# A deeper ring for gathered token rows in the expert phase, moved to another SBUF region, with a fixed set of gather semaphores and a later result scatter

A Trainium2 kernel in raw Bass, reviewed for correctness before it was run.

## The reference

~~~python
import numpy as np
import jax
import jax.numpy as jnp
def _softmax(x, axis=-1):
    return jax.nn.softmax(x, axis=axis)
def _gelu(x):
    return jax.nn.gelu(x, approximate=True)
def _silu(x):
    return jax.nn.silu(x)
def _sigmoid(x):
    return jax.nn.sigmoid(x)
def _layernorm(x, axis=-1, eps=1e-05):
    m = jnp.mean(x, axis=axis, keepdims=True)
    v = jnp.var(x, axis=axis, keepdims=True)
    return (x - m) / jnp.sqrt(v + eps)
def _scatter_add(tgt, idx, src, axis=0):
    return tgt.at[idx].add(src)
def _segment_sum(src, seg, n):
    return jax.ops.segment_sum(src, seg, n)
kernel_name = 'mk_sandwich_d1_jaxref_r8_13f8a5'
def setup_inputs(seed: int=0):
    np.random.seed(seed)
    _w = jnp.asarray
    def _L0_attn_setup():
        import jax, jax.numpy as jnp
        import numpy as np
        HEADS, DIM_HEAD, LANDMARKS, PINV_ITERS = (8, 64, 32, 6)
        WQK_DIM = 32
        CONV_K = 33
        def moore_penrose_pinv(x, iters):
            I = jnp.eye(x.shape[-1], dtype=x.dtype)
            abs_x = jnp.abs(x)
            scale = jnp.max(abs_x.sum(-1)) * jnp.max(abs_x.sum(-2))
            z = jnp.swapaxes(x, -1, -2) / scale
            for _ in range(iters):
                xz = x @ z
                z = 0.25 * z @ (13 * I - xz @ (15 * I - xz @ (7 * I - xz)))
            return z
        def nystrom_attention(x, qkv_w, out_w, out_b, conv_w):
            b, n, d = x.shape
            h, dh, m = (HEADS, DIM_HEAD, LANDMARKS)
            scale = dh ** (-0.5)
            qkv = x @ qkv_w
            q, k, v = jnp.split(qkv, 3, axis=-1)
            split = lambda t: t.reshape(b, n, h, dh).transpose(0, 2, 1, 3)
            q, k, v = (split(q) * scale, split(k), split(v))
            l = n // m
            q_l = q.reshape(b, h, m, l, dh).mean(axis=3)
            k_l = k.reshape(b, h, m, l, dh).mean(axis=3)
            attn1 = jax.nn.softmax(jnp.einsum('bhid,bhjd->bhij', q, k_l), axis=-1)
            attn2 = jax.nn.softmax(jnp.einsum('bhid,bhjd->bhij', q_l, k_l), axis=-1)
            attn3 = jax.nn.softmax(jnp.einsum('bhid,bhjd->bhij', q_l, k), axis=-1)
            attn2_inv = moore_penrose_pinv(attn2, PINV_ITERS)
            out = attn1 @ (attn2_inv @ (attn3 @ v))
            pad = CONV_K // 2
            res = jax.lax.conv_general_dilated(v, conv_w, window_strides=(1, 1), padding=((pad, pad), (0, 0)), dimension_numbers=('NCHW', 'OIHW', 'NCHW'), feature_group_count=h)
            out = out + res
            out = out.transpose(0, 2, 1, 3).reshape(b, n, h * dh)
            return out @ out_w + out_b
        def _reference_tuple_inner(dense, adj_rows, adj_cols, adj_vals, wq, wk, wv_w, wv_b, qkv_w, out_w, out_b, conv_w):
            b, n, d = dense.shape
            xg = nystrom_attention(dense, qkv_w, out_w, out_b, conv_w)
            enc = xg[0] + dense
            q = enc @ wq
            k = enc @ wk
            scores = jnp.einsum('bid,bjd->bij', q, k) / jnp.sqrt(jnp.float32(WQK_DIM))
            data = scores[0]
            contrib = adj_vals * data[adj_rows, adj_cols]
            A_raw = jax.ops.segment_sum(contrib, adj_rows, num_segments=n)
            alpha = jax.nn.softmax(A_raw)
            value = dense @ wv_w + wv_b
            xl = alpha[:, None] * value
            wei = jax.nn.sigmoid(-xl)
            sw = wei * wei
            xo = xl * 2 * sw + 2 * enc * (1 - sw)
            return (xo, A_raw)
        key = jax.random.key(seed)
        ks = jax.random.split(key, 12)
        n, d, E = (1024, 128, 16384)
        inner = HEADS * DIM_HEAD
        s = lambda fan: (1.0 / np.sqrt(fan)).astype(np.float32) if isinstance(fan, np.ndarray) else np.float32(1.0 / np.sqrt(fan))
        return {'dense': jax.random.normal(ks[0], (1, n, d), jnp.float32), 'adj_rows': jax.random.randint(ks[1], (E,), 0, n), 'adj_cols': jax.random.randint(ks[2], (E,), 0, n), 'adj_vals': jax.random.uniform(ks[3], (E,), jnp.float32), 'wq': jax.random.normal(ks[4], (d, WQK_DIM), jnp.float32) * s(d), 'wk': jax.random.normal(ks[5], (d, WQK_DIM), jnp.float32) * s(d), 'wv_w': jax.random.normal(ks[6], (d, d), jnp.float32) * s(d), 'wv_b': jnp.zeros((d,), jnp.float32), 'qkv_w': jax.random.normal(ks[7], (d, 3 * inner), jnp.float32) * s(d), 'out_w': jax.random.normal(ks[8], (inner, d), jnp.float32) * s(inner), 'out_b': jnp.zeros((d,), jnp.float32), 'conv_w': jax.random.normal(ks[9], (HEADS, 1, CONV_K, 1), jnp.float32) * s(CONV_K)}
    _L0_attn_in = _L0_attn_setup()
    def _L0_ffn_setup():
        import jax, jax.numpy as jnp
        import numpy as np
        B, L, D = (4, 64, 128)
        E, TOP_K = (16, 4)
        F = 4 * D
        key = jax.random.key(seed)
        ks = jax.random.split(key, 6)
        scale = 0.02
        return {'x': jax.random.normal(ks[0], (B, L, D), jnp.float32), 'keys': jax.random.normal(ks[1], (E, D), jnp.float32), 'w1': jax.random.normal(ks[2], (E, F, D), jnp.float32) * scale, 'b1': jnp.zeros((E, F), jnp.float32), 'w2': jax.random.normal(ks[3], (E, D, F), jnp.float32) * scale, 'b2': jnp.zeros((E, D), jnp.float32), 'rw': jax.random.normal(ks[4], (E, D), jnp.float32) * scale, 'rb': jnp.zeros((E,), jnp.float32)}
    _L0_ffn_in = _L0_ffn_setup()
    _d = {'L0_attn_dense': _L0_attn_in['dense'], 'L0_attn_adj_rows': _L0_attn_in['adj_rows'], 'L0_attn_adj_cols': _L0_attn_in['adj_cols'], 'L0_attn_adj_vals': _L0_attn_in['adj_vals'], 'L0_attn_wq': _L0_attn_in['wq'], 'L0_attn_wk': _L0_attn_in['wk'], 'L0_attn_wv_w': _L0_attn_in['wv_w'], 'L0_attn_wv_b': _L0_attn_in['wv_b'], 'L0_attn_qkv_w': _L0_attn_in['qkv_w'], 'L0_attn_out_w': _L0_attn_in['out_w'], 'L0_attn_out_b': _L0_attn_in['out_b'], 'L0_attn_conv_w': _L0_attn_in['conv_w'], 'L0_ffn_keys': _L0_ffn_in['keys'], 'L0_ffn_w1': _L0_ffn_in['w1'], 'L0_ffn_b1': _L0_ffn_in['b1'], 'L0_ffn_w2': _L0_ffn_in['w2'], 'L0_ffn_b2': _L0_ffn_in['b2'], 'L0_ffn_rw': _L0_ffn_in['rw'], 'L0_ffn_rb': _L0_ffn_in['rb']}
    _x0 = _d['L0_attn_dense']
    _d['L0_attn_dense'] = jax.random.normal(jax.random.fold_in(jax.random.key(seed), 1), (8, 512, 128), dtype=_x0.dtype)
    del _x0
    return _d
def reference(L0_attn_dense, L0_attn_adj_rows, L0_attn_adj_cols, L0_attn_adj_vals, L0_attn_wq, L0_attn_wk, L0_attn_wv_w, L0_attn_wv_b, L0_attn_qkv_w, L0_attn_out_w, L0_attn_out_b, L0_attn_conv_w, L0_ffn_keys, L0_ffn_w1, L0_ffn_b1, L0_ffn_w2, L0_ffn_b2, L0_ffn_rw, L0_ffn_rb):
    def _L0_attn_ref(dense, adj_rows, adj_cols, adj_vals, wq, wk, wv_w, wv_b, qkv_w, out_w, out_b, conv_w):
        import jax, jax.numpy as jnp
        import numpy as np
        HEADS, DIM_HEAD, LANDMARKS, PINV_ITERS = (8, 64, 32, 6)
        WQK_DIM = 32
        CONV_K = 33
        def moore_penrose_pinv(x, iters):
            I = jnp.eye(x.shape[-1], dtype=x.dtype)
            abs_x = jnp.abs(x)
            scale = jnp.max(abs_x.sum(-1)) * jnp.max(abs_x.sum(-2))
            z = jnp.swapaxes(x, -1, -2) / scale
            for _ in range(iters):
                xz = x @ z
                z = 0.25 * z @ (13 * I - xz @ (15 * I - xz @ (7 * I - xz)))
            return z
        def nystrom_attention(x, qkv_w, out_w, out_b, conv_w):
            b, n, d = x.shape
            h, dh, m = (HEADS, DIM_HEAD, LANDMARKS)
            scale = dh ** (-0.5)
            qkv = x @ qkv_w
            q, k, v = jnp.split(qkv, 3, axis=-1)
            split = lambda t: t.reshape(b, n, h, dh).transpose(0, 2, 1, 3)
            q, k, v = (split(q) * scale, split(k), split(v))
            l = n // m
            q_l = q.reshape(b, h, m, l, dh).mean(axis=3)
            k_l = k.reshape(b, h, m, l, dh).mean(axis=3)
            attn1 = jax.nn.softmax(jnp.einsum('bhid,bhjd->bhij', q, k_l), axis=-1)
            attn2 = jax.nn.softmax(jnp.einsum('bhid,bhjd->bhij', q_l, k_l), axis=-1)
            attn3 = jax.nn.softmax(jnp.einsum('bhid,bhjd->bhij', q_l, k), axis=-1)
            attn2_inv = moore_penrose_pinv(attn2, PINV_ITERS)
            out = attn1 @ (attn2_inv @ (attn3 @ v))
            pad = CONV_K // 2
            res = jax.lax.conv_general_dilated(v, conv_w, window_strides=(1, 1), padding=((pad, pad), (0, 0)), dimension_numbers=('NCHW', 'OIHW', 'NCHW'), feature_group_count=h)
            out = out + res
            out = out.transpose(0, 2, 1, 3).reshape(b, n, h * dh)
            return out @ out_w + out_b
        def _reference_tuple_inner(dense, adj_rows, adj_cols, adj_vals, wq, wk, wv_w, wv_b, qkv_w, out_w, out_b, conv_w):
            b, n, d = dense.shape
            xg = nystrom_attention(dense, qkv_w, out_w, out_b, conv_w)
            enc = xg[0] + dense
            q = enc @ wq
            k = enc @ wk
            scores = jnp.einsum('bid,bjd->bij', q, k) / jnp.sqrt(jnp.float32(WQK_DIM))
            data = scores[0]
            contrib = adj_vals * data[adj_rows, adj_cols]
            A_raw = jax.ops.segment_sum(contrib, adj_rows, num_segments=n)
            alpha = jax.nn.softmax(A_raw)
            value = dense @ wv_w + wv_b
            xl = alpha[:, None] * value
            wei = jax.nn.sigmoid(-xl)
            sw = wei * wei
            xo = xl * 2 * sw + 2 * enc * (1 - sw)
            return (xo, A_raw)
        return _reference_tuple_inner(dense, adj_rows, adj_cols, adj_vals, wq, wk, wv_w, wv_b, qkv_w, out_w, out_b, conv_w)[0]
    def _L0_ffn_ref(x, keys, w1, b1, w2, b2, rw, rb):
        import jax, jax.numpy as jnp
        import numpy as np
        B, L, D = (4, 64, 128)
        E, TOP_K = (16, 4)
        F = 4 * D
        diff = x[:, :, None, :] - keys
        dist2 = jnp.sum(diff * diff, axis=-1)
        logits = -dist2 + jnp.einsum('bld,ed->ble', x, rw) + rb
        topv, topi = jax.lax.top_k(logits, TOP_K)
        w = jax.nn.softmax(topv, axis=-1)
        hidden = jax.nn.gelu(jnp.einsum('bld,efd->blef', x, w1) + b1, approximate=False)
        exp_out = jnp.einsum('blef,edf->bled', hidden, w2) + b2
        sel = jnp.take_along_axis(exp_out, topi[..., None], axis=2)
        fused = jnp.sum(w[..., None] * sel, axis=2)
        return fused
    x = L0_attn_dense
    x = x + _layernorm(_L0_attn_ref(_layernorm(x, axis=-1), L0_attn_adj_rows, L0_attn_adj_cols, L0_attn_adj_vals, L0_attn_wq, L0_attn_wk, L0_attn_wv_w, L0_attn_wv_b, L0_attn_qkv_w, L0_attn_out_w, L0_attn_out_b, L0_attn_conv_w), axis=-1)
    x = x + _layernorm(_L0_ffn_ref(_layernorm(x, axis=-1), L0_ffn_keys, L0_ffn_w1, L0_ffn_b1, L0_ffn_w2, L0_ffn_b2, L0_ffn_rw, L0_ffn_rb), axis=-1)
    return x
_drawn_inputs = setup_inputs
def setup_inputs(seed=0):
    import zlib
    import numpy as np
    out = dict(_drawn_inputs(seed))
    spreads = {'L0_attn_wv_b': (0.0, 0.8),
     'L0_attn_out_b': (0.0, 0.1),
     'L0_ffn_b1': (0.0, 0.1),
     'L0_ffn_b2': (0.0, 0.1),
     'L0_ffn_rb': (0.0, 0.8)}
    factors = {'L0_attn_adj_vals': 3.797,
     'L0_attn_wq': 4.042,
     'L0_attn_wk': 4.391,
     'L0_attn_wv_w': 3.844,
     'L0_ffn_rw': 2.833}
    for name, (base, spread) in spreads.items():
        noise = np.random.default_rng([zlib.crc32(name.encode()), seed]).standard_normal(out[name].shape)
        drawn = base * np.exp(spread * noise) if base else spread * noise
        out[name] = jnp.asarray(drawn.astype(out[name].dtype))
    for name, factor in factors.items():
        out[name] = (out[name] * factor).astype(out[name].dtype)
    return out
~~~

## The kernel before

This version passed the check below.

Parts that the change does not touch are left out, as marked.

~~~python
import concourse.bass as bass
from concourse import mybir
from contextlib import ExitStack
def sandwich_kernel(nc, dense, adj_rows, adj_cols, adj_vals, wq, wk, wv_w, wv_b, qkv_w, wq_t, wk_t, out_w, out_b,
                    conv_pad, keys_t, w1_t, b1_t, w2_t, b2, rw_t, rb, out):
    fp32 = mybir.dt.float32
    bf16 = mybir.dt.bfloat16
    fp16 = mybir.dt.float16
    i32 = mybir.dt.int32
    ALU = mybir.AluOpType
    ACT = mybir.ActivationFunctionType
    AX = mybir.AxisListType
    P = 128
    B, N, D = dense.shape
    NT = N // P
    T = B * NT
    H, DH, L = 8, 64, 32
    LW = N // L
    HG = P // L
    HP = H // 2
    G2 = H // HG
    PINV = 6
    KC = 33
    HALO = KC // 2
    WIN = P + 2 * HALO
    BAND_CUTS = [min(N, H * WIN - c) for c in range(0, H * WIN, N)]
    EDGES = adj_rows.shape[0]
    EC = EDGES // P
    EG = 8
    EACT = 2
    NG = EC // EG
    QK = wq.shape[1]
    NS = 3
    E, TOPK = keys_t.shape[1], 4
    F = w1_t.shape[2]
    FC = F // P
    EPS = 1e-5
    S = 2
    TS = T // S
    JT = TS * TOPK
    NI = JT + E - 1
    JALL, IALL = S * JT, S * NI
    XW = D + 2 * E
    RING = 8
    SLOTS = 32
    LEAD = 3
    BEHIND = 28
    GRP = 4
    XR = 12
    WR = 4
    BEHIND_2 = 13
    HB = [4, 2]
    POOL_PRE = NT + 1
    LANES_ACT = TS - 2
    ctx = ExitStack()
    with ctx:
        def sb(name, shape, dt=fp32):
            return ctx.enter_context(nc.sbuf_tensor(name, shape, dt))
        def sem(name):
            return ctx.enter_context(nc.semaphore(name))
        x = sb("x", [P, T, D])
        xn = sb("xn", [P, T, D])
        xnT = sb("xnT", [P, T * P])
        value = sb("value", [P, T, D])
        early = sb("early", [P, 3 * H * DH + 2 * H * D + NT * D + H * WIN + NT * H * DH + G2 * N])
        cursor = [0]
        def of_early(parts, width):
            cursor[0] += width
            return early[0:parts, cursor[0] - width:cursor[0]]
        wqkv_sb = of_early(P, 3 * H * DH)
        wqT_sb = of_early(P, HP * D).rearrange("p (c d) -> p c d", c=HP)
        wkT_sb = of_early(P, HP * D).rearrange("p (c d) -> p c d", c=HP)
        outw_sb = of_early(P, NT * D).rearrange("p (c d) -> p c d", c=NT)
        band = of_early(P, H * WIN).rearrange("p (h m) -> p h m", h=H)
        v_sb = of_early(P, NT * H * DH).rearrange("p (t n) -> p t n", t=NT)
        p1T = of_early(P, G2 * N).rearrange("p (g n) -> p g n", g=G2)
        wv_sb = sb("wv_sb", [P, D])
        wvb_row = sb("wvb_row", [P, D])
        outb_row = sb("outb_row", [P, D])
        wq_sb = sb("wq_sb", [P, QK])
        wk_sb = sb("wk_sb", [P, QK])
        keysT = sb("keysT", [P, E])
        rwT = sb("rwT", [P, E])
        rb_row = sb("rb_row", [P, E])
        BT = P // E
        b2_bd = sb("b2_bd", [P, BT * D])
        ident = sb("ident", [P, P])
        flip = sb("flip", [P, P])
        ident_c = sb("ident_c", [P, L])
        identw = sb("identw", [P, 2, G2, L])
        blk_l = sb("blk_l", [P, P // LW])
        blk_j = sb("blk_j", [P, HG, L])
        blk_d = sb("blk_d", [P, HG, DH])
        ones = sb("ones", [P, P])
        eps_c = sb("eps_c", [P, 2])
        of_table = sb("of_table", [P, 3])
        zeros = sb("zeros", [P, N], bf16)
        iota_e = sb("iota_e", [P, E])
        iota_c = sb("iota_c", [P, NT])
        iota_r = sb("iota_r", [P, N], fp16)
        stats = sb("stats", [P, T, 6])
        mv = sb("mv", [P, T, 2])
        std = sb("std", [P, T])
        rstd = sb("rstd", [P, T])
        xlT = sb("xlT", [P, B * L])
        EDGE_OC, EDGE_OR = EDGES // 2, EDGES // 2 + NT * EG * P
        WB = F + FC
        shared = sb("shared", [P, max(EDGE_OR + EG * N, E * (WB + FC * D))])
        colb = shared[:, 0:EDGE_OC].bitcast(fp16)
        oh_c = shared[:, EDGE_OC:EDGE_OR].bitcast(bf16).rearrange("p (a c n) -> p a c n", a=2, c=NT)
        oh_r = shared[:, EDGE_OR:EDGE_OR + EG * N].bitcast(bf16).rearrange("p (a j n) -> p a j n", a=2, j=EG)
        EDGE_OR1 = EDGE_OR + EG * N // 2
        qlT, klT = [shared[:, EDGE_OR1 + i * HP * B * L:EDGE_OR1 + (i + 1) * HP * B * L]
                    .rearrange("p (c n) -> p c n", c=HP) for i in range(2)]
        p1 = xnT[:, 2 * N:4 * N].rearrange("p (a j) -> p a j", j=L)
        p3 = xnT[:, 4 * N:6 * N].rearrange("p (g n) -> p g n", g=G2)
        p3T = xnT[:, 6 * N:8 * N].rearrange("p (g t n) -> p g t n", g=G2, t=NT)
        band_up = shared[:, EDGE_OC:EDGE_OC + H * WIN].rearrange("p (h m) -> p h m", h=H)
        outT = shared[:, EDGE_OR1:EDGE_OR1 + NT * N].rearrange("p (c n) -> p c n", c=NT)
        w2_sb = shared[:, E * WB:E * (WB + FC * D)].rearrange("p (e c d) -> p e c d", e=E, c=FC)
        BH = B // S
        XL = 2 * BH * D
        xl = [m[:, a:a + n * XL // 2].rearrange("p (a b d) -> p a b d", a=n, b=BH)
              for m, a, n in ((xnT, 0, 2), (shared, WR * WB, NT))]
        sg = [m[:, a:a + 2 * XL].rearrange("p (a b d) -> p a b d", a=NT, b=BH)
              for m, a in ((xnT, XL), (shared, WR * WB + 2 * XL))]
        TE = TS * E
        att = sb("att", [P, 7, N])
# ... lines 129 to 157 left out
        col_dram = nc.dram_tensor("col_dram", [EDGES], fp16, kind="Internal").ap()
# ... lines 159 to 168 left out
        attf = att[:, :, :].rearrange("p a n -> p (a n)")
        taken = [0]
        def of_att(width):
            taken[0] += width
            return attf[:, taken[0] - width:taken[0]]
        logits, tmp_e, k0, k1, k2, k3, pos_e = [of_att(TE).rearrange("p (t e) -> p t e", t=TS) for _ in range(7)]
        chosen = pos_e
        after = attf[:, 0:JT * E // 2].bitcast(bf16).rearrange("p (j e) -> p j e", e=E)
        top8 = of_att(TS * 8).rearrange("p (t k) -> p t k", t=TS)
        topi = of_att(TS * 8).bitcast(mybir.dt.uint32).rearrange("p (t k) -> p t k", t=TS)
        chosen_b = of_att(TE // 2).bitcast(bf16).rearrange("p (t e) -> p t e", t=TS)
        pos, lane, tile_of, pos_i, lane_i = [of_att(TS * TOPK).rearrange("p (t k) -> p t k", t=TS) for _ in range(5)]
        pos_i, lane_i = pos_i.bitcast(i32), lane_i.bitcast(i32)
        start_e = of_att(E)
        thr_i, thr = of_att(E).bitcast(i32), of_att(E)
        YW = 2 * D
        yk_0 = attf[:, 0:3 * TOPK * YW].rearrange("p (a k n) -> p a k n", a=3, k=TOPK)
        gates = attf[:, 3 * TOPK * YW:3 * TOPK * YW + TE].rearrange("p (t e) -> p t e", t=TS)
        x2n = sb("x2n", [P, T])
        comb = sb("comb", [P, E])
        ksq = sb("ksq", [P, E])
        lbias = sb("lbias", [P, E])
        upper = sb("upper", [P, P], bf16)
        ones_b = sb("ones_b", [P, P], bf16)
        code = sb("code", [P, T])
        row_of = sb("row_of", [P, T])
        place = sb("place", [P, JT])
        ncode = sb("ncode", [P, T])
        iota_p = sb("iota_p", [P, 1])
        blk_cmp = sb("blk_cmp", [P, E])
        blk_exp = sb("blk_exp", [P, 1])
        exp_row = sb("exp_row", [1, 2 * P], i32)
        xd = [nc.dram_tensor(f"xd{h}", [P * TS, XW], fp32, kind="Internal").ap() for h in range(S)]
        yd = nc.dram_tensor("yd", [TOPK * P * T, D], fp32, kind="Internal").ap()
        xT_ring = xnT[:, 0:2 * N].rearrange("p (a n) -> p a n", a=2)
        xrow = xnT[:, 2 * N:2 * N + TS * XW].rearrange("p (t w) -> p t w", w=XW)
        tot, cum = [xnT[:, 7 * N + i * TE:7 * N + (i + 1) * TE].rearrange("p (e t) -> p e t", e=E) for i in range(2)]
        HOT = TOPK * P // 2
        hot_lane, hot_tile, away = [[
            m[:, a:a + n * k * w // 2].bitcast(fp16).rearrange("p (a k n) -> p a k n", a=n, k=k)
            for n, (m, a) in zip(ns, at)] for ns, k, w, at in (
                (HB, TOPK, P, ((early, 0), (xnT, 0))),
                ((TS, HB[1]), TOPK, JT, ((early, 3 * SLOTS * D // 2), (xnT, HB[1] * HOT))),
                (HB, 1, P, ((early, HB[0] * HOT), (xnT, 7 * N))))]
        khots = attf[:, 2 * TE:(2 + TOPK) * TE].rearrange("p (k t e) -> p k t e", k=TOPK, t=TS)
        khot_pos = xnT[:, 0:TOPK * TE].rearrange("p (k t e) -> p k t e", k=TOPK, t=TS)
        scaled = xnT[:, 2 * N:2 * N + TS * D].rearrange("p (t d) -> p t d", d=D)
        part_of = [early[:, 2 * N + k * TE:2 * N + (k + 1) * TE].rearrange("p (t e) -> p t e", t=TS) for k in range(TOPK)]
        xgT = early[:, 0:SLOTS * D].rearrange("p (a d) -> p a d", a=SLOTS)
        yg = early[:, SLOTS * D:2 * SLOTS * D].rearrange("p (a d) -> p a d", a=SLOTS)
        idx_src, idx_dst = [early[:, 2 * SLOTS * D + i * JALL:2 * SLOTS * D + (i + 1) * JALL].bitcast(mybir.dt.uint32)
                            for i in range(2)]
        valf = value[:, :, :].rearrange("p t d -> p (t d)")
        work = [0]
        def of_work(width):
            work[0] += width
            return valf[:, work[0] - width:work[0]]
        xg = of_work(XR * XW).rearrange("p (a d) -> p a d", a=XR)
        hT = of_work(2 * F).rearrange("p (a f) -> p a f", a=2)
        own_f = of_work(SLOTS * 2 * E)
        own = own_f.rearrange("p (a n) -> p a n", a=SLOTS)
        zero_r = attf[:, 3 * TOPK * YW + TE:3 * TOPK * YW + 2 * TE]
        w1_now = shared[:, 0:WR * WB].rearrange("p (a f) -> p a f", a=WR)
        w1b = nc.dram_tensor("w1b", [P, E, WB], fp32, kind="Internal").ap()
        mask = [attf[:, 3 * TOPK * YW - JT * E // 2:3 * TOPK * YW].bitcast(bf16).rearrange("p (j e) -> p j e", e=E),
                sb("mask_1", [P, JT, E], bf16)]
        gT = pinv_c[:, 2 * WB + JALL:2 * WB + JALL + TE].rearrange("p (q n) -> p q n", n=P)
        YCHUNKS = TS * D // YW
        yk = shared[:, 0:TOPK * TS * D].rearrange("p (k n) -> p k n", k=TOPK)
        YCUTS = [0, 2, 4, 8, TS]
        YPOOL = 4
        khot = [k0, k1, k2, k3]
        topf = idx_f[:, 0, :].rearrange("p (t k) -> p t k", t=T)
        gsum = p1m
        bank = [ctx.enter_context(nc.psum_tensor(f"bank{i}", [P, 512], fp32)) for i in range(8)]
        x_in = [sem(f"x_in{i}") for i in range(4)]
        wv_in, wqkv_in, wt_in, encw_in, band_in = [sem(s) for s in (
            "wv_in", "wqkv_in", "wt_in", "encw_in", "band_in")]
        edge_in, col_moved, ffnc_in = [sem(s) for s in ("edge_in", "col_moved", "ffnc_in")]
        w_in = sem("w_in")
        const_step, const_ready = sem("const_step"), sem("const_ready")
        dve_step, act_step = sem("dve_step"), sem("act_step")
        stat_ready, std_ready, xn_ready, xnT_ps, xnT_ready, val_ps, val_ready, xl_ready = [sem(s) for s in (
            "stat_ready", "std_ready", "xn_ready", "xnT_ps", "xnT_ready", "val_ps", "val_ready", "xl_ready")]
        xl_ps, ql_ps, ql_ready, kl_ps, kl_ready, v_ps, v_ready = [sem(s) for s in (
            "xl_ps", "ql_ps", "ql_ready", "kl_ps", "kl_ready", "v_ps", "v_ready")]
        a2_ps, row_shift, row_exp = [sem(s) for s in ("a2_ps", "row_shift", "row_exp")]
        r_ps, r1_ready, r3_ready, s3_ps, s3_max, p3_ready, p3T_ps, p3T_ready, a3v_ps, a3v_ready = [sem(s) for s in (
            "r_ps", "r1_ready", "r3_ready", "s3_ps", "s3_max", "p3_ready", "p3T_ps", "p3T_ready", "a3v_ps", "a3v_ready")]
        s1_ps, p1_ready, p1T_ps, p1T_ready = [sem(s) for s in ("s1_ps", "p1_ready", "p1T_ps", "p1T_ready")]
        xT_ready = sem("xT_ready")
        band_ps, band_ready = sem("band_ps"), sem("band_ready")
        xT_ps, max_ready, max_ps, ohr_act = [sem(s) for s in ("xT_ps", "max_ready", "max_ps", "ohr_act")]
        pz_ps, t_ready, pzT_ready, tz_ps, zn_ps, z_ready, zT_ready = [sem(s) for s in (
            "pz_ps", "t_ready", "pzT_ready", "tz_ps", "zn_ps", "z_ready", "zT_ready")]
        m_ps, m_ready, conv_ps, outT_ready, xg_ps, enc0_ready, enc_ready = [sem(s) for s in (
            "m_ps", "m_ready", "conv_ps", "outT_ready", "xg_ps", "enc0_ready", "enc_ready")]
        encT_k_q_ps, encT_ready, q_ready, ksp_ready = [sem(s) for s in (
            "encT_k_q_ps", "encT_ready", "q_ready", "ksp_ready")]
        colT_need, colT_ps, colT_ready = [sem(s) for s in ("colT_need", "colT_ps", "colT_ready")]
        ohc_ready, ohr_ready, kg_ps, kv_ready, kvu_ready, kvr_ready, kvs_ready, g_done = [sem(s) for s in (
            "ohc_ready", "ohr_ready", "kg_ps", "kv_ready", "kvu_ready", "kvr_ready", "kvs_ready",
            "g_done")]
        alpha_ps, arow_ready, aexp_ready = [sem(s) for s in ("alpha_ps", "arow_ready", "aexp_ready")]
        alpha_ready, gated_done, sw_ready, x2_ready, norm_ready, value_sum = [sem(s) for s in (
            "alpha_ready", "gated_done", "sw_ready", "x2_ready", "norm_ready", "value_sum")]
        comb_ready, ksq_ps, logit_ps, lshift, lexp = [sem(s) for s in (
            "comb_ready", "ksq_ps", "logit_ps", "lshift", "lexp")]
        xd_done, chosen_ready, prefix_ps, bexp_ready, bexp_ps, exp_ready = [sem(s) for s in (
            "xd_done", "chosen_ready", "prefix_ps", "bexp_ready", "bexp_ps", "exp_ready")]
        hot_ready, hot_used = sem("hot_ready"), sem("hot_used")
        sorted_ready, hot_lane_ready, idx_ready = [sem(s) for s in ("sorted_ready", "hot_lane_ready", "idx_ready")]
        gates_ready, yk_used = sem("gates_ready"), sem("yk_used")
        gT_ps, gT_ready, own_ready = sem("gT_ps"), sem("gT_ready"), sem("own_ready")
        xg_in, y_out = [[sem(f"{s}{i}") for i in range(n)] for s, n in (("xg_in", XR), ("y_out", RING))]
        xgT_ps, xgT_ready, up_ps, h_ready, down_ps, y_ready = [sem(s) for s in (
            "xgT_ps", "xgT_ready", "up_ps", "h_ready", "down_ps", "y_ready")]
        w1_in = [sem(f"w1_in{s}") for s in range(WR)]
        yk_in, pool_done = [sem(f"yk_in{i}") for i in range(3 + len(YCUTS) - 1)], sem("pool_done")
        out_ready, out_done = sem("out_ready"), sem("out_done")
        block = ctx.enter_context(nc.Block())
        def tok(t):
            return slice(t * P, (t + 1) * P)
        def loaded(b):
            return min(b, 2 + b // 4)
        def freed(eng, sem, count):
            if count > 0:
                eng.wait_ge(sem, count)
        def step_of(n):
            return n // JT * NI + n % JT
        def tile_at(i):
            return i // NI * JT + min(i % NI, JT - 1)
        def brought(i):
            if i < NI:
                return min(JT, tile_at(i) + 2 + min(i, LEAD)) + min(max(0, i - LIST_STEP - 3), 2 + LEAD)
            return min(JALL, tile_at(i) + 2 + LEAD)
        def hots_of(i):
            j = i - HOT_STEP
            return TS + j // 3 * 2 + j % 3 if 0 <= j < 3 * TS // 2 and j % 3 < 2 else None
        HOT_STEP, LIST_STEP = 44, 69
        def x2T_bank(b):
            return bank[b % 2] if b < BH else bank[5]
        def bias_bank(q):
            return bank[2 + 4 * (q % 2)] if q < 4 else bank[4]
        def expert(eng, i):
            at = i // NI * P + i % NI
            _, e = nc.values_load_multi_w_load_instructions(
                exp_row[0:1, at:at + 1], engines=[eng.engine], min_val=0, max_val=E - 1,
                skip_runtime_bounds_check_because="the row is clamped to 0..E-1 when it is made")
            return e[0]
        def slot_of(i, e):
            return (i // NI * JT + i % NI - e) & (SLOTS - 1)
        def over_b(ap, t):
            return ap[:, :, :].rearrange("p (b t) d -> p t b d", t=NT)[:, t, :, :]
        def over_part(ap, t, h):
            return over_b(ap, t)[:, h * BH:(h + 1) * BH, :]
        def tiles(h):
            return slice(h * TS, (h + 1) * TS)
        def yk_at(h, c):
            return (yk_in[c % 3], 16 * (c // 3 + 1)) if h == 0 else (yk_in[3 + c], 16)
        def stored(h):
            return yd.rearrange("(k s p t) d -> s p k (t d)", k=TOPK, s=S, p=P)[h, :, :, :]
        def of_vector(c):
            n = YCUTS[c + 1] - YCUTS[c]
            return YCUTS[c], YCUTS[c + 1] - n // YPOOL
        def of_pool(c):
            return of_vector(c)[1], YCUTS[c + 1]
        def act_lane(t):
            return t < LANES_ACT or t >= TS
        def act_lanes(t):
            return t + 1 if t < LANES_ACT else LANES_ACT + max(0, t + 1 - TS)
        def of_pair(r, o):
# ... lines 341 to 344 left out
        def _(sp):
# ... lines 346 to 367 left out
            sp.dma_start(w1b[:, :, 0:F], w1_t).then_inc(w_in, 16)
            sp.dma_start(w1b[:, :, F:WB], b1_t).then_inc(w_in, 16)
            sp.wait_ge(colT_ready, 1)
            sp.dma_start(col_dram.rearrange("(c e) -> c e", e=P), colT[:, :]).then_inc(col_moved, 16)
# ... lines 372 to 388 left out
            def first_weights(i):
                e = expert(sp, i)
                freed(sp, h_ready, i - WR + 1)
                sp.dma_start(w1_now[:, i % WR, :], w1b[:, bass.ds(e, 1), :].rearrange("p a f -> p (a f)"))\
                  .then_inc(w1_in[i % WR], 16)
            def finish(i):
                j = i - NI - 16
                if j == 0:
                    for s in range(RING):
                        sp.wait_ge(y_out[s], 16 * JT // RING)
                if 0 <= j < 3 * YCHUNKS and j % 3 == 0:
                    c = j // 3
# ... lines 401 to 408 left out
            for i in range(IALL):
# ... lines 410 to 414 left out
                elif i >= NI:
                    finish(i)
            for s in range(RING):
                sp.wait_ge(y_out[s], 16 * JALL // RING)
            for c, (t, e) in enumerate(zip(YCUTS, YCUTS[1:])):
                sp.dma_start(yk[:, :, t * D:e * D], stored(1)[:, :, t * D:e * D]).then_inc(yk_at(1, c)[0], 16)
# ... lines 421 to 424 left out
        def _(pool):
# ... lines 426 to 448 left out
            for m, w in ((blk_j, L), (blk_d, DH)):
                step(pool.memset(m[:, :, :], 1.0))
                step(pool.affine_select(out=m[:, :, :], in_=m[:, :, :], compare_op=ALU.is_ge, fill=0.0,
                                        base=0, pattern=[[-L, HG], [0, w]], channel_multiplier=1))
                step(pool.affine_select(out=m[:, :, :], in_=m[:, :, :], compare_op=ALU.is_ge, fill=0.0,
                                        base=L - 1, pattern=[[L, HG], [0, w]], channel_multiplier=-1))
            pool.memset(b2_bd[:, :], 0.0)
            pool.iota(iota_c[:, :], pattern=[[P, NT]], base=0, channel_multiplier=1,
                      allow_small_or_imprecise_dtypes=True)
            pool.iota(iota_r[:, :], pattern=[[1, N]], base=0, channel_multiplier=0,
                      allow_small_or_imprecise_dtypes=True).then_inc(const_ready, 1)
            step(pool.memset(upper[:, :], 1.0))
            pool.affine_select(out=upper[:, :], in_=upper[:, :], compare_op=ALU.is_gt, fill=0.0, base=0,
                               pattern=[[1, P]], channel_multiplier=-1)
            pool.memset(ones_b[:, :], 1.0)
            def iota(out, pattern, base, mult):
                return pool.iota(out, pattern=pattern, base=base, channel_multiplier=mult,
                                 allow_small_or_imprecise_dtypes=True)
            iota(code[:, :], [[0, S], [1, TS]], 0, TS)
            iota(ncode[:, :], [[0, S], [-1, TS]], 0, -TS)
            iota(row_of[:, :], [[P * TS, S], [1, TS]], 0, TS)
            iota(place[:, :], [[P, JT]], 0, 1)
            iota(iota_p[:, :], [[0, 1]], 0, 1).then_inc(const_ready, 1)
            pool.wait_ge(enc_ready, 1)
            for t in range(NT):
                if t == 0:
                    pool.wait_ge(gated_done, NT)
                elif t == 1:
                    pool.wait_ge(x2_ready, BH)
                elif t == NT - 1:
                    pool.wait_ge(gated_done, NT + 1)
                pool.wait_ge(sw_ready, NT + t + 1)
                step(pool.tensor_tensor(out=xl[1][:, t, :, :], in0=xl[1][:, t, :, :], in1=over_part(xn, t, 1),
                                        op=ALU.subtract))
                step(pool.tensor_tensor(out=xl[1][:, t, :, :], in0=xl[1][:, t, :, :], in1=sg[1][:, t, :, :],
                                        op=ALU.mult))
                pool.tensor_tensor(out=over_part(xn, t, 1), in0=over_part(xn, t, 1), in1=xl[1][:, t, :, :],
                                   op=ALU.add).then_inc(pool_done, 1)
            pool.wait_ge(lexp, 1)
            pool.wait_ge(chosen_ready, 1)
            step(pool.tensor_tensor(out=gates[:, :, :], in0=gates[:, :, :], in1=chosen_b[:, :, :], op=ALU.mult))
            pool.sem_inc(pool_done, 1)
            pool.wait_ge(lexp, TOPK)
            step(pool.tensor_tensor(out=part_of[1][:, :, :], in0=part_of[1][:, :, :], in1=part_of[2][:, :, :], op=ALU.add))
            step(pool.tensor_tensor(out=part_of[3][:, :, :], in0=part_of[3][:, :, :],
                                    in1=row_of[:, tiles(0)].unsqueeze(2).broadcast_to([P, TS, E]), op=ALU.add))
            step(pool.tensor_tensor(out=xrow[:, :, D + E:XW], in0=part_of[1][:, :, :], in1=part_of[3][:, :, :], op=ALU.add))
            pool.wait_ge(sorted_ready, 3)
            pool.tensor_tensor(out=xrow[:, :, D:D + E], in0=gates[:, :, :],
                               in1=gsum[:, tiles(0)].unsqueeze(2).broadcast_to([P, TS, E]), op=ALU.mult)\
                .then_inc(gates_ready, 1)
            pool.tensor_tensor(out=gates[:, :, :], in0=gates[:, :, :],
                               in1=gsum[:, tiles(0)].unsqueeze(2).broadcast_to([P, TS, E]), op=ALU.mult)\
                .then_inc(gates_ready, 1)
            def rows(n):
                if n >= XR:
                    pool.wait_ge(own_ready, 3 * ((n - XR) // GRP) + 1)
                pool.indirect_dma_start(out=xg[:, n % XR, :], out_offset=None, in_=xd[n // JT][:, :],
                                        in_offset=bass.IndirectOffsetOnAxis(ap=idx_src[:, n:n + 1], axis=0))\
                    .then_inc(xg_in[n % XR], 16)
            def results(m):
                pool.wait_ge(y_ready, step_of(m) + E)
                pool.indirect_dma_start(out=yd[:, :],
                                        out_offset=bass.IndirectOffsetOnAxis(ap=idx_dst[:, m:m + 1], axis=0),
                                        in_=yg[:, m % SLOTS, :], in_offset=None).then_inc(y_out[m % RING], 16)
            pool.wait_ge(pool_done, POOL_PRE)
            pool.wait_ge(idx_ready, 1)
            pool.wait_ge(xd_done, 16)
            for n in range(JT):
                rows(n)
                if n >= BEHIND:
                    results(n - BEHIND)
            for m in range(JT - BEHIND, JT - BEHIND_2):
                results(m)
            pool.wait_ge(idx_ready, 2)
            pool.wait_ge(xd_done, 32)
            for n in range(JT, JT + BEHIND_2):
                rows(n)
                results(n - BEHIND_2)
            for n in range(JT + BEHIND_2, JT + BEHIND):
                rows(n)
            for n in range(JT + BEHIND, JALL):
                rows(n)
                results(n - BEHIND)
            for m in range(JALL - BEHIND, JALL):
                results(m)
            for c in range(len(YCUTS) - 1):
                t0, t1 = of_pool(c)
                if t0 == t1:
                    pool.sem_inc(pool_done, 1)
                    continue
                pool.wait_ge(*yk_at(1, c))
                for k in range(TOPK):
                    ins = pool.tensor_tensor(out=xn[:, TS + t0:TS + t1, :], in0=xn[:, TS + t0:TS + t1, :],
                                             in1=yk[:, k, t0 * D:t1 * D].rearrange("p (t d) -> p t d", d=D),
                                             op=ALU.add)
                    if k < TOPK - 1:
                        step(ins)
                ins.then_inc(pool_done, 1)
        @block.scalar
        def _(act):
            steps = [0]
            def step(ins):
                steps[0] += 1
                ins.then_inc(act_step, 1)
                act.wait_ge(act_step, steps[0])
            act.wait_ge(const_ready, 1)
            def table(n, function):
                act.activation(of_table[:, n:n + 1], eps_c[:, 0:1], function)
            def band_copy(c):
                w = BAND_CUTS[c]
                act.wait_ge(band_ps, c + 1)
                act.activation(band[:, :, :].rearrange("p h m -> p (h m)")[:, c * N:c * N + w], bank[4 + c][:, 0:w],
                               ACT.Copy).then_inc(band_ready, 1)
            def deviation(b):
                act.wait_ge(stat_ready, b + 1)
                act.activation(std[:, b * NT:(b + 1) * NT], mv[:, b * NT:(b + 1) * NT, 1], ACT.Sqrt,
# ... lines 566 to 783 left out
            def gelu(i):
                act.wait_ge(up_ps, i + 1)
                freed(act, down_ps, i - 1)
                for c in range(FC):
                    ins = act.activation(hT[:, i % 2, tok(c)], bank[2 + i % 2][:, tok(c)], ACT.Gelu,
                                         bias=w1_now[:, i % WR, F + c:F + c + 1])
                ins.then_inc(h_ready, 1)
            def xT_copy(n):
# ... lines 792 to 816 left out
        def _(dve):
# ... lines 818 to 1169 left out
            def targets(h):
                step(v.scalar_tensor_tensor(out=pos_e[:, :, :], in0=khot[1][:, :, :], scalar=float(P * T),
                                            in1=per_tile(row_of, h), op0=ALU.mult, op1=ALU.add))
                step(v.scalar_tensor_tensor(out=pos_e[:, :, :], in0=khot[2][:, :, :], scalar=float(2 * P * T),
                                            in1=pos_e[:, :, :], op0=ALU.mult, op1=ALU.add))
                step(v.scalar_tensor_tensor(out=xrow[:, :, D + E:XW], in0=khot[3][:, :, :], scalar=float(3 * P * T),
                                            in1=pos_e[:, :, :], op0=ALU.mult, op1=ALU.add))
            def counts(h):
# ... lines 1178 to 1398 left out
            def bring(g):
                n, h = g * GRP, g * GRP // JT
                s, r, j = n % SLOTS, n % XR, n % JT
                dve.wait_ge(xgT_ps, n + GRP)
                v.tensor_tensor(out=own[:, s:s + GRP, :].rearrange("p j (a e) -> p j a e", a=2),
                                in0=xg[:, r:r + GRP, D:XW].rearrange("p j (a e) -> p j a e", a=2),
                                in1=mask[h][:, j:j + GRP, :].unsqueeze(2).broadcast_to([P, GRP, 2, E]),
                                op=ALU.mult).then_inc(own_ready, 1)
                if n >= SLOTS:
                    for m in range(n, n + GRP):
                        dve.wait_ge(y_out[m % RING], 16 * ((m - SLOTS) // RING + 1))
                v.memset(yg[:, s:s + GRP, :], 0.0).then_inc(own_ready, 1)
                dve.wait_ge(own_ready, 3 * g + 1)
# ... lines 1412 to 1443 left out
            CUTS = len(YCUTS) - 1
# ... lines 1445 to 1461 left out
        def _(pe):
# ... lines 1463 to 1752 left out
                mm(bank[5][:, 0:TE], upper[:, :], flat, start=True, stop=True).then_inc(prefix_ps, 1)
                mm(bank[5][:, TE:2 * TE], ones_b[:, :], flat, start=True, stop=True).then_inc(prefix_ps, 1)
            def table(t):
                h, s = t // TS, t % HB[t // TS]
                if act_lane(t):
                    pe.wait_ge(hot_lane_ready, act_lanes(t))
                pe.wait_ge(hot_ready, t + 1 + t // NT + 1 if h == 0 else TS + TS // NT + 2 * (t - TS + 1))
                for k in range(TOPK):
                    ins = mm(bank[5][:, 0:JT], hot_lane[h][:, s, k, :], hot_tile[h][:, hot_slot(t), k, :],
                             start=(t % TS == 0 and k == 0), stop=(t % TS == TS - 1 and k == TOPK - 1))
                ins.then_inc(hot_used, 1)
            def step_experts(h):
                pe.wait_ge(bexp_ready, h + 1)
                mm(bank[7 - 3 * h][0:1, 0:P], blk_exp[:, 0:1], ident[:, :], start=True, stop=True).then_inc(bexp_ps, 1)
            def gates_T(h):
                pe.wait_ge(gates_ready, 2 * h + 2)
                transposes(lambda q: bank[4][:, TE + q * P:TE + (q + 1) * P],
                           lambda q: gates[:, q * BT:(q + 1) * BT, :].rearrange("p t e -> p (t e)"), TS // BT)\
                    .then_inc(gT_ps, 1)
            def bias_rows(q):
                pe.wait_ge(gT_ready, max(q, 1) if q < 4 else q + 2)
                mm(bias_bank(q)[:, :], gT[:, q % 4 // 2, :], b2_bd[:, (q % 2) * 512:(q % 2 + 1) * 512],
                   start=True, stop=True).then_inc(gT_ps, 1)
            for b in range(BH):
                x2_T(b)
                if b >= 1:
                    router(b - 1)
            router(BH - 1)
            pe.wait_ge(const_ready, 3)
            prefix(0)
            for t in range(TS):
                table(t)
            step_experts(0)
            gates_T(0)
            for q in range(BH):
                bias_rows(q)
            def prepare(i):
                if i in (14, 16, 18, 20):
                    b = BH + (i - 14) // 2
                    x2_T(b)
                    if b > BH:
                        router(b - 1)
                elif i == 22:
                    router(B - 1)
                elif i == 35:
                    prefix(1)
                elif i == HOT_STEP + 16:
                    step_experts(1)
                if hots_of(i - 1):
                    table(hots_of(i - 1))
            def finish(i):
                j = i - NI
                if j == 1:
                    gates_T(1)
                elif j in (4, 6, 8, 10):
                    bias_rows(4 + (j - 4) // 2)
            def rows_T(n):
                pe.wait_ge(xg_in[n % XR], 16 * (n // XR + 1))
                freed(pe, xgT_ready, n - 1)
                nc.tensor.transpose(bank[n % 2][:, 0:P], xg[:, n % XR, 0:D], ident[:, :]).then_inc(xgT_ps, 1)
            def up(i, e):
                pe.wait_ge(xgT_ready, tile_at(i) + 1)
                pe.wait_ge(w1_in[i % WR], 16 * (i // WR + 1))
                freed(pe, h_ready, i - 1)
                x_now = xgT[:, bass.ds(slot_of(i, e), 1), :].rearrange("p a d -> p (a d)")
                for c in range(FC):
                    ins = mm(bank[2 + i % 2][:, tok(c)], w1_now[:, i % WR, tok(c)], x_now, start=True, stop=True)
                ins.then_inc(up_ps, 1)
            def down(i, e):
                pe.wait_ge(h_ready, i + 1)
                freed(pe, y_ready, i - 1)
                for c in range(FC):
                    ins = mm(bank[6 + i % 2][:, 0:D], hT[:, i % 2, tok(c)], w2_sb[:, bass.ds(e, 1), c, :]
                             .rearrange("p a d -> p (a d)"), start=(c == 0), stop=(c == FC - 1))
                ins.then_inc(down_ps, 1)
            pe.wait_ge(exp_ready, 1)
            pe.wait_ge(w_in, 48)
            for n in range(brought(0)):
                rows_T(n)
            pe.wait_ge(gT_ready, 5)
            before, e, after_e = None, None, expert(pe, 0)
            for i in range(IALL):
                before, e = e, after_e
                up(i, e)
                if i + 1 == NI:
                    pe.wait_ge(exp_ready, 2)
                if i + 1 < IALL:
                    after_e = expert(pe, i + 1)
                for n in range(brought(i), brought(i + 1)):
                    rows_T(n)
                if i >= 1:
                    down(i - 1, before)
                if i < NI:
                    prepare(i)
                else:
                    finish(i)
            down(IALL - 1, e)
def kernel(**inputs):
    import numpy as np
    import concourse.bacc as bacc
    from concourse.bass_utils import run_bass_kernel_spmd
    a = {k.split("_", 2)[2]: np.asarray(v) for k, v in inputs.items()}
    E, F, D = a["w1"].shape
    P, DH = 128, 64
    H = a["qkv_w"].shape[1] // (3 * DH)
    taps = a["conv_w"].reshape(H, -1)
    K = taps.shape[1]
    conv_pad = np.zeros((H, 2 * P - 2 + K), taps.dtype)
    conv_pad[:, P - 1:P - 1 + K] = taps[:, ::-1]
    def heads(w):
        return w.reshape(D, H, DH).transpose(2, 1, 0)
    arrays = dict(
        dense=a["dense"], adj_rows=a["adj_rows"], adj_cols=a["adj_cols"], adj_vals=a["adj_vals"], wq=a["wq"],
        wk=a["wk"], wv_w=a["wv_w"], wv_b=a["wv_b"], qkv_w=a["qkv_w"], wq_t=heads(a["qkv_w"][:, :H * DH]),
        wk_t=heads(a["qkv_w"][:, H * DH:2 * H * DH]), out_w=a["out_w"], out_b=a["out_b"], conv_pad=conv_pad,
# ... lines 1868 to 1871 left out
    args = {k: nc.dram_tensor(f"in_{k}", v.shape, mybir.dt.from_np(v.dtype), kind="ExternalInput").ap()
            for k, v in arrays.items()}
    args["out"] = nc.dram_tensor("out_x", a["dense"].shape, mybir.dt.float32, kind="ExternalOutput").ap()
# ... lines 1875 to 1878 left out
~~~

## The change

The expert phase gathers token rows from DRAM into the ring `xg`. This version doubles the ring from 12 to 24 slots so that the Pool queue can issue gathers further ahead of TensorE and VectorE. The larger ring no longer fits in `value` beside `hT` and `own`, so it moves to the part of `shared` behind the four resident `w1` slots. The 12 gather semaphores stay, each now serving two slots, and Pool waits for the previous gather on a semaphore before it issues the next. `BEHIND` grows to 36, so result scatters trail the gathers by more.

~~~diff
--- before.py
+++ after.py
@@ -43,11 +43,12 @@
     XW = D + 2 * E
     RING = 8
     SLOTS = 32
     LEAD = 3
-    BEHIND = 28
+    BEHIND = 36
     GRP = 4
-    XR = 12
+    XR = 24
+    XSEM = 12
     WR = 4
     BEHIND_2 = 13
     HB = [4, 2]
     POOL_PRE = NT + 1
@@ -222,9 +223,9 @@
         work = [0]
         def of_work(width):
             work[0] += width
             return valf[:, work[0] - width:work[0]]
-        xg = of_work(XR * XW).rearrange("p (a d) -> p a d", a=XR)
+        xg = shared[:, WR * WB:WR * WB + XR * XW].rearrange("p (a d) -> p a d", a=XR)
         hT = of_work(2 * F).rearrange("p (a f) -> p a f", a=2)
         own_f = of_work(SLOTS * 2 * E)
         own = own_f.rearrange("p (a n) -> p a n", a=SLOTS)
         zero_r = attf[:, 3 * TOPK * YW + TE:3 * TOPK * YW + 2 * TE]
@@ -279,9 +280,9 @@
         hot_ready, hot_used = sem("hot_ready"), sem("hot_used")
         sorted_ready, hot_lane_ready, idx_ready = [sem(s) for s in ("sorted_ready", "hot_lane_ready", "idx_ready")]
         gates_ready, yk_used = sem("gates_ready"), sem("yk_used")
         gT_ps, gT_ready, own_ready = sem("gT_ps"), sem("gT_ready"), sem("own_ready")
-        xg_in, y_out = [[sem(f"{s}{i}") for i in range(n)] for s, n in (("xg_in", XR), ("y_out", RING))]
+        xg_in, y_out = [[sem(f"{s}{i}") for i in range(n)] for s, n in (("xg_in", XSEM), ("y_out", RING))]
         xgT_ps, xgT_ready, up_ps, h_ready, down_ps, y_ready = [sem(s) for s in (
             "xgT_ps", "xgT_ready", "up_ps", "h_ready", "down_ps", "y_ready")]
         w1_in = [sem(f"w1_in{s}") for s in range(WR)]
         yk_in, pool_done = [sem(f"yk_in{i}") for i in range(3 + len(YCUTS) - 1)], sem("pool_done")
@@ -502,11 +503,13 @@
                 .then_inc(gates_ready, 1)
             def rows(n):
                 if n >= XR:
                     pool.wait_ge(own_ready, 3 * ((n - XR) // GRP) + 1)
+                if n >= XSEM:
+                    pool.wait_ge(xg_in[n % XSEM], 16 * (n // XSEM))
                 pool.indirect_dma_start(out=xg[:, n % XR, :], out_offset=None, in_=xd[n // JT][:, :],
                                         in_offset=bass.IndirectOffsetOnAxis(ap=idx_src[:, n:n + 1], axis=0))\
-                    .then_inc(xg_in[n % XR], 16)
+                    .then_inc(xg_in[n % XSEM], 16)
             def results(m):
                 pool.wait_ge(y_ready, step_of(m) + E)
                 pool.indirect_dma_start(out=yd[:, :],
                                         out_offset=bass.IndirectOffsetOnAxis(ap=idx_dst[:, m:m + 1], axis=0),
@@ -1806,9 +1809,9 @@
                     gates_T(1)
                 elif j in (4, 6, 8, 10):
                     bias_rows(4 + (j - 4) // 2)
             def rows_T(n):
-                pe.wait_ge(xg_in[n % XR], 16 * (n // XR + 1))
+                pe.wait_ge(xg_in[n % XSEM], 16 * (n // XSEM + 1))
                 freed(pe, xgT_ready, n - 1)
                 nc.tensor.transpose(bank[n % 2][:, 0:P], xg[:, n % XR, 0:D], ident[:, :]).then_inc(xgT_ps, 1)
             def up(i, e):
                 pe.wait_ge(xgT_ready, tile_at(i) + 1)
~~~

## The check

The check is the build for the chip, then a run in the instruction-level simulator with its race detector on. The run must end, and the outputs must be finite and agree with the reference within bounds. The ways it can end:

A. it passes
B. a data race: two accesses to the same memory (SBUF, PSUM or DRAM) that nothing orders, a PSUM bank conflict among them
C. a semaphore race: a wait that different increments can meet, or an increment or clear that is not ordered with a wait and can change what the wait sees
D. deadlock or hang: instructions wait on each other for ever, whether the build finds the cycle, the simulator stops, or the run times out
E. NaN or inf turns up in an output or on the way
F. wrong values: finite, but they differ from the reference by more than the check allows
G. a read of memory that was never written or still holds another tile's data, or an access out of bounds
H. the build refuses the kernel: no space, an operand or instruction that the hardware rules do not allow, or a check of the builder such as low-precision accumulation
I. the chip stops the program with an error

## The review, before the run

**New home of `xg`.** `WB` = 516 and `WR * WB` = 2064, so `xg` takes columns 2064 to 5904 of `shared` (24 × 160 = 3840). `w1_now` ends at 2064 and `w2_sb` starts at 8256, so neither overlaps.

The earlier tenants are `xl[1]` (2064–4112) and `sg[1]` (4112–6160), and before them `colb`. Pool is the last visible user of `xl[1]` and `sg[1]`. Each of its intermediate operations is waited on through `step`, and each final add increments `pool_done`. `pool.wait_ge(pool_done, POOL_PRE)` needs 5, which is all four adds plus the `sem_inc`. ScalarE's work there is ordered by `sw_ready`, up to 8. The first gather therefore comes after all of it.

The later tenant is `yk` (0–8192) for half 1. SP loads it only after `y_out` reaches its full count. That count follows `y_ready`, which follows VectorE's `own` multiply and the transposes. This is ordered.

**`value` after the move.** `hT` is now columns 0–1024 and `own` 1024–2048, that is, tiles 0 to 15. The old `xg` gathers overwrote tiles 0 to 14 earlier, behind the same Pool waits. The first GELU and the first `own` write both follow a gather through `xg_in` and `xgT_ps`, so they are later still. Tile 15 belongs to the same strided `over_part` group as tiles 3, 7 and 11, which were already covered.

**Slot reuse.** `rows(n)` waits for `own_ready` at `3*((n-24)//4)+1`, the `own` multiply of the group that holds tile n−24. That multiply follows `dve.wait_ge(xgT_ps, n + GRP)`, so both readers of the slot are finished. 24 is a multiple of `GRP`, so `xg[:, r:r + GRP, ...]` never wraps.

**Gather semaphores.** Slots n and n+12 share a semaphore. The Trainium skill's page "DMA: Bandwidth & Descriptors" warns that two DMAs in flight on one semaphore can fill each other's count. `pool.wait_ge(xg_in[n % XSEM], 16 * (n // XSEM))` requires gather n−12 to have landed before gather n is issued. PE waits for `16 * (n // XSEM + 1)`, which only gather n can complete. Index and count agree on both sides. A later increment only raises a value that PE tests with `>=`.

**Deadlock, with `BEHIND` = 36 above `SLOTS` = 32.** This is the least trusted place.
- `bring` of tile n needs `y_out` of n−32. With the distance `BEHIND`, that scatter is issued after `rows(n+4)`, which needs the `own` group of tile n−20 and gather n−8, already issued, to have landed. No cycle follows.
- First reuse: tile 32 needs `results(0)`, issued after `rows(36)`. That gather needs the group of tile 12, and the scatter needs 16 finished steps.
- `rows(77..99)` run with no scatter between them. `rows(99)` needs group 18 (tiles 72–75), whose predecessors need `y_out` only up to tile 39. All of `results(0..63)` are already issued.
- `results(64)` follows `rows(100)` and needs step 94 finished. That step is tile 79 and needs rows only up to the mid-eighties.
- SP's wait for all first-half scatters depends only on scatters issued before `rows(77)`.

**Coverage.** Scatters run 0–27, 28–50, 51–63, 64–91, 92–127, each once. Gathers run 0–63, 64–76, 77–99, 100–127. `results(127)` needs 142 + 16 = 158 = `IALL`.

**Unchanged and safe.**
- `y_out` keeps its eight semaphores and its Pool queue. Every scatter is still held by the same `y_ready` value, so its overlap is as in the passing version.
- `brought`, the `xgT` and `yg` rings and the PSUM banks are untouched.
- No tensor or semaphore is added. Offset 2064 keeps fp32 alignment.
- Each gather fills a whole 160-column row before it is read. The arithmetic is unchanged.

**Residual doubt.** An alias of `shared` columns 2064–5904 in code not shown, used during second-half routing, would race with the gathers. The visible routing buffers live in `att`, `early`, `xnT` and separate tensors.

Chances: A 86%, B 5%, C 3%, D 3%, E 0.5%, F 1%, G 0.5%, H 0.5%, I 0.5%.

Forecast: A

## The result

The version failed with a semaphore race.

~~~text
SemaphoreRace: DVE (I-6501) waits for semaphore $227 y_out0 >= 16, which can be met by Pool (I-1815) (incremented it to 16) and also by Pool (I-1887) (incremented it to 32): on hardware the wait may pass after either.
~~~

## The repair

A later version passed the same check. Against the failing version:

~~~diff
--- before.py
+++ after.py
@@ -505,18 +505,20 @@
                 if n >= XR:
                     pool.wait_ge(own_ready, 3 * ((n - XR) // GRP) + 1)
                 if n >= XSEM:
                     pool.wait_ge(xg_in[n % XSEM], 16 * (n // XSEM))
                 pool.indirect_dma_start(out=xg[:, n % XR, :], out_offset=None, in_=xd[n // JT][:, :],
                                         in_offset=bass.IndirectOffsetOnAxis(ap=idx_src[:, n:n + 1], axis=0))\
                     .then_inc(xg_in[n % XSEM], 16)
             def results(m):
                 pool.wait_ge(y_ready, step_of(m) + E)
+                if m >= RING:
+                    pool.wait_ge(y_out[m % RING], 16 * (m // RING))
                 pool.indirect_dma_start(out=yd[:, :],
                                         out_offset=bass.IndirectOffsetOnAxis(ap=idx_dst[:, m:m + 1], axis=0),
                                         in_=yg[:, m % SLOTS, :], in_offset=None).then_inc(y_out[m % RING], 16)
             pool.wait_ge(pool_done, POOL_PRE)
             pool.wait_ge(idx_ready, 1)
             pool.wait_ge(xd_done, 16)
             for n in range(JT):
                 rows(n)
                 if n >= BEHIND:
~~~

## Why

**The waiter.** In `bring(g)`, VectorE waits `dve.wait_ge(y_out[m % RING], 16 * ((m - SLOTS) // RING + 1))`. With `RING = 8` and `SLOTS = 32`, a threshold of 16 on `y_out0` occurs only for m = 32, in `bring(8)`. The wait is meant to show that `results(0)` has finished reading `yg` slot 0, which the following `v.memset(yg[:, s:s + GRP, :], 0.0)` clears.

**The increments.** `results(m)` adds 16 to `y_out[m % RING]`. The first two on `y_out0` are m = 0 (to 16) and m = 8 (to 32), the two Pool instructions in the message. In the failing version Pool never waits on `y_out`, so both scatters can be in flight together.

**Nothing holds `results(8)` back until after the wait.**
- It waits for `y_ready` ≥ 8 + 16 = 24.
- `bring(8)` first needs `xgT_ps` ≥ 36. `brought(30)` is 35 and `brought(31)` is 36, so PE transposes tile 35 in iteration 30. By then `down(28)` has waited for `y_ready` ≥ 27.
- The waits of `rows(44)`, which stands before `results(8)` on Pool, are also met by then: `own_ready` ≥ 16 belongs to group 5, and the `xg_in` wait is for gather 32.

**What the change altered.** With `BEHIND = 28`, Pool's order was `rows(28)`, `results(0)`, then `rows(29)` to `rows(35)`, each followed by the next scatter. `bring(8)` needs gather 35 to have landed, and that gather was issued after `results(0)` on the same queue. With `BEHIND = 36`, `results(0)` comes after `rows(36)`. Every gather that `bring(8)` needs is now issued before that scatter, so the `y_out0` wait alone must prove that it landed. It cannot, because `results(8)` feeds the same count.

This would also explain why the earlier version passed. The Trainium skill's page "DMA: Bandwidth & Descriptors" says that a semaphore write lands only after every earlier write from the same SDMA engine, and that all 16 engines post for a Pool-issued DMA. A full count on a later gather then covers an earlier scatter. How the checker models this is not shown, so this part is inference. No run of `BEHIND = 36` without the larger ring, or of the larger ring with `BEHIND = 28`, is shown.

**The repair.** These lines remove the fault:

`if m >= RING:`
`    pool.wait_ge(y_out[m % RING], 16 * (m // RING))`

Before `results(8)` is issued, Pool waits for `y_out0` ≥ 16, which at that point only `results(0)` can supply. The same holds at every later m, for example 128 before `results(64)`. Each semaphore then has at most one scatter in flight, and VectorE's threshold for scatter k can be met only by scatters up to k.

This is a cure and does more than quiet the check: the wait now proves what the memset relies on. It adds no cycle, since Pool waits only for a DMA it has already issued. The repaired version passed with `BEHIND = 36`, `XR = 24` and the new place of `xg` unchanged, so the move of `xg` and the `xg_in` scheme were not at fault.

## On a chip

It can do harm on a chip. The Trainium skill's page "DMA: Bandwidth & Descriptors" says that two DMAs in flight on one semaphore can fill each other's count, with stale data observed on trn2. By the code, VectorE could then zero a `yg` slot that an engine of the older scatter has not yet read, and wrong rows would go silently to `yd`; no chip run of this kernel is shown.

## The review in hindsight

The miss is in the closing list: "`y_out` keeps its eight semaphores and its Pool queue. Every scatter is still held by the same `y_ready` value, so its overlap is as in the passing version." It was assumed that an unchanged `y_ready` threshold keeps everything around the scatter unchanged. The place of `results(m)` among the gathers on Pool had changed, and `bring` depends on those gathers.

The review had the decisive fact in its deadlock section: "tile 32 needs `results(0)`, issued after `rows(36)`". It used that only to look for a cycle. Set beside `bring(8)`, which needs gathers only up to tile 35, it shows that nothing but the `y_out0` wait covers the scatter.

The rule about two DMAs on one semaphore was cited correctly and applied to `xg_in` alone. Applied to `y_out`, it asks what makes `results(8)` wait for `results(0)`. No line of `results` did, while `rows` had just gained exactly such a wait.

## What to carry to other kernels

When DMAs share a small set of completion semaphores, check each semaphore for a wait that keeps the next DMA on it from being issued before the previous one has landed. A passing version without that wait may lean on an indirect order, such as a later transfer on the same queue that the consumer also awaits. When a change moves DMAs relative to one another on their queue, recheck every semaphore those DMAs increment, including those whose own lines did not change.
